# A change to a kernel

A Trainium2 kernel in Tile for eight cores. Each change is traced through the code before it is run; then its result is given, and at the end why.

## The inputs

From the reference program:

~~~python
kernel_name = 'mk_recurrent_d1_jaxref_r4_dee1c3'
_drawn_inputs = setup_float32
def setup_float32(seed: int=0):
    np.random.seed(seed)
    _w = jnp.asarray
    def _L0_attn_setup():
        import jax, jax.numpy as jnp
        import numpy as np
        B, S, H = (4, 512, 512)
        key = jax.random.key(0)
        k1, k2, k3 = jax.random.split(key, 3)
        xav_qkv = float(np.sqrt(6.0 / (H + 3 * H)))
        xav_out = float(np.sqrt(6.0 / (H + H)))
        return {'hidden_states': jax.random.normal(k1, (B, S, H), dtype=jnp.float32), 'w_qkv': jax.random.uniform(k2, (3 * H, H), minval=-xav_qkv, maxval=xav_qkv, dtype=jnp.float32), 'b_qkv': jnp.zeros((3 * H,), dtype=jnp.float32), 'w_out': jax.random.uniform(k3, (H, H), minval=-xav_out, maxval=xav_out, dtype=jnp.float32), 'b_out': jnp.zeros((H,), dtype=jnp.float32)}
    _L0_attn_in = _L0_attn_setup()
    def _L0_ffn_setup():
        import jax, jax.numpy as jnp
        import numpy as np
        TOP_K = 2
        EPS = 1e-06
        key = jax.random.key(0)
        ks = jax.random.split(key, 5)
        B, S, D, E = (4, 512, 512, 8)
        sd = 1.0 / np.sqrt(D)
        return {'x': jax.random.normal(ks[0], (B, S, D), jnp.float32), 'router_w': jax.random.normal(ks[1], (D, E), jnp.float32) * sd, 'router_b': jnp.zeros((E,), jnp.float32), 'expert_w': jax.random.normal(ks[2], (E, D, D), jnp.float32) * sd, 'expert_b': jnp.zeros((E, D), jnp.float32), 'proj_w': jax.random.normal(ks[3], (D, D), jnp.float32) * sd, 'proj_b': jnp.zeros((D,), jnp.float32), 'norm_w': jnp.ones((D,), jnp.float32)}
    _L0_ffn_in = _L0_ffn_setup()
    _d = {'L0_attn_hidden_states': _L0_attn_in['hidden_states'], 'L0_attn_w_qkv': _L0_attn_in['w_qkv'], 'L0_attn_b_qkv': _L0_attn_in['b_qkv'], 'L0_attn_w_out': _L0_attn_in['w_out'], 'L0_attn_b_out': _L0_attn_in['b_out'], 'L0_ffn_router_w': _L0_ffn_in['router_w'], 'L0_ffn_router_b': _L0_ffn_in['router_b'], 'L0_ffn_expert_w': _L0_ffn_in['expert_w'], 'L0_ffn_expert_b': _L0_ffn_in['expert_b'], 'L0_ffn_proj_w': _L0_ffn_in['proj_w'], 'L0_ffn_proj_b': _L0_ffn_in['proj_b'], 'L0_ffn_norm_w': _L0_ffn_in['norm_w']}
    _x0 = _d['L0_attn_hidden_states']
    _d['L0_attn_hidden_states'] = jax.random.normal(jax.random.fold_in(jax.random.key(0), 1), (2, 1024, 512), dtype=_x0.dtype)
    del _x0
    return _d
def setup_float32(seed=0):
    import zlib
    import numpy as np
    out = dict(_drawn_inputs(seed))
    spreads = {'L0_attn_b_qkv': (0.0, 0.1),
     'L0_attn_b_out': (0.0, 0.1),
     'L0_ffn_router_b': (0.0, 0.446),
     'L0_ffn_expert_b': (0.0, 0.8),
     'L0_ffn_proj_b': (0.0, 0.387),
     'L0_ffn_norm_w': (1.0, 0.2)}
    factors = {}
    for name, (base, spread) in spreads.items():
        noise = np.random.default_rng([zlib.crc32(name.encode()), seed]).standard_normal(out[name].shape)
        drawn = base * np.exp(spread * noise) if base else spread * noise
        out[name] = jnp.asarray(drawn.astype(out[name].dtype))
    for name, factor in factors.items():
        out[name] = (out[name] * factor).astype(out[name].dtype)
    return out
def setup_inputs():
    return {k: jnp.asarray(v).astype(jnp.bfloat16) for k, v in setup_float32(0).items()}
~~~

## The kernel

This version passes the check below. Lines that stand in the diff are not repeated here, as marked.

~~~python
import concourse.bass as bass
from concourse import mybir
from concourse.libnrt import (
    PhysicalAddress,
    get_dma_mask_from_physical,
    logical_to_physical_core_id,
)
from concourse.kernels.custom_comms.operand import DstId, remote_transfer
BF = mybir.dt.bfloat16
F32 = mybir.dt.float32
U32 = mybir.dt.uint32
U16 = mybir.dt.uint16
I32 = mybir.dt.int32
ENG = mybir.EngineType
WHY = "counts and prefix sums over the 512 (token, choice) slots of this core"
ACT = mybir.ActivationFunctionType
ALU = mybir.AluOpType
AX = mybir.AxisListType
GROUPS = [list(range(8))]
SC = 1.0 / (512.0 ** 0.5)
def input_shard_spec():
    return {"L0_attn_hidden_states": ("core_a", None, None)}
def send_to_rank0(tc, cc, sem, src, dst_of):
    for arm in tc.SwitchCoreId([mybir.EngineType.Pool], n=128):
        first = arm.logical - arm.logical % 8
        rank = arm.logical % 8
        phys = [logical_to_physical_core_id(first + r, 0, trn_type="TRN2") for r in range(8)]
        masks = [get_dma_mask_from_physical(p, phys[0]) for p in phys]
        pa = PhysicalAddress.from_phys(phys[0])
        if rank == 0:
            cc.wait_entry_barrier(synchronizes=[])
            cc.wait_inc(sem, sum(bin(m).count("1") for m in masks[1:]), acquire=[dst_of(r) for r in range(1, 8)])
        else:
            cc.remote_dma_fused([
                remote_transfer(
                    dst_ids=[DstId(rid=pa.rid, pnc=pa.pnc)],
                    dma_engine_mask=masks[rank],
                    remote_sem=sem.sem,
                    src=src,
                    dst=dst_of(rank),
                )
            ])
def kernel(tc, ins, outs):
    nc = tc.nc
    x = ins["L0_attn_hidden_states"][:, :, :]
    wqkv = ins["L0_attn_w_qkv"][:, :]
    bqkv = ins["L0_attn_b_qkv"][:]
    wo = ins["L0_attn_w_out"][:, :]
    bo = ins["L0_attn_b_out"][:]
    rw = ins["L0_ffn_router_w"][:, :]
    rb = ins["L0_ffn_router_b"][:]
    ew = ins["L0_ffn_expert_w"][:, :, :]
    eb = ins["L0_ffn_expert_b"][:, :]
    pw = ins["L0_ffn_proj_w"][:, :]
    pb = ins["L0_ffn_proj_b"][:]
    nw = ins["L0_ffn_norm_w"][:]
    out = outs[0][:, :, :]
# ... lines 58 to 66 stand in the diff
            uid[0] += 1
# ... lines 68 to 75 stand in the diff
        rbt = ct([128, 8], BF, "rbt")
        xt = [ct([128, 2, 512], BF, f"xt{s}") for s in range(4)]
        xr = x.flatten_outer_dims().rearrange("(s p n) d -> s p n d", p=128, n=2)
        ewt = [ct([128, 4, 512], BF, f"ew{e}") for e in range(8)]
        wqT = ct([128, 4, 512], BF, "wqT")
        wvT = ct([128, 4, 512], BF, "wvT")
        woT = ct([128, 4, 512], BF, "woT")
        wkn = ct([128, 4, 512], BF, "wkn")
        pwt = ct([128, 4, 512], BF, "pwt")
        bor = ct([1, 512], BF, "bor")
        pbt = ct([128, 512], BF, "pbt")
        nwt = ct([128, 512], BF, "nwt")
        def lde(e):
            nc.sync.dma_start(out=ewt[e][:], in_=ew[e].rearrange("(c p) f -> p c f", p=128))
        with tc.manual_schedule():
            nc.scalar.dma_start(out=vrows[:], in_=bqkv.rearrange("(c p) -> c p", p=128))
            nc.scalar.dma_start(out=rwt[:], in_=rw.rearrange("(c p) e -> p c e", p=128))
# ... lines 93 to 105 stand in the diff
            nc.gpsimd.memset(onesq[:], 1.0)
            upper = ct([128, 128], BF, "upper")
            nc.gpsimd.affine_select(
                out=upper[:], in_=onesq[:, 0:128], compare_op=ALU.is_gt, fill=0.0, base=0,
                pattern=[[1, 128]], channel_multiplier=-1)
            def iota(shape, name, pattern, cm):
                t = ct(shape, F32, name)
# ... lines 113 to 120 stand in the diff
            plo = ct([128, 2], F32, "plo")
            ploi = ct([128, 2], I32, "ploi")
# ... lines 123 to 146 stand in the diff
            for t, v in ((pbt, pb), (nwt, nw)):
                nc.sync.dma_start(out=t[:], in_=v.unsqueeze(0).broadcast_to([128, 512]))
            nc.sync.dma_start(out=bor[:], in_=bo.unsqueeze(0))
            nc.sync.dma_start_transpose(out=wvT[:], in_=wqkv[1024:1536, :])
# ... lines 151 to 160 stand in the diff
                nc.vector.bn_stats(st[:], xt[0][:, n, :])
                mv = ct([128, 2], F32, "mv")
                nc.vector.bn_aggr(mv[:], st[:])
                ve = ct([128, 1], F32, "ve")
                nc.vector.tensor_scalar(ve[:], mv[:, 1:2], 1e-5, None, op0=ALU.add)
                rstd = ct([128, 1], F32, "rstd")
                nc.gpsimd.tensor_tensor(rstd[:], ve[:], nhalf[:, 0:1], op=ALU.pow)
                mvs.append(mv)
# ... lines 169 to 178 stand in the diff
                for n in range(2):
                    st = ct([128, 6], F32, "st")
                    nc.vector.bn_stats(st[:], xt[s][:, n, :])
                    sts.append(st)
                for n in range(2):
                    nc.vector.bn_aggr(mv[:, n, :], sts[n][:])
                ve = ct([128, 2], F32, "ve")
# ... lines 186 to 216 stand in the diff
            mi = ct([128, 2, 8], U32, "mi")
            for n in range(2):
# ... lines 219 to 316 stand in the diff
                sme = ct([128, 1], F32, "sme")
                nc.scalar.activation(pe[:], p[:].rearrange("p a b -> p (a b)"), ACT.Exp, bias=nm[:], scale=SC, accum_out=sme[:])
                return pe, sme
            def normal(pe, sme):
                rs = ct([128, 1], F32, "rs")
                nc.vector.reciprocal(rs[:], sme[:])
                pn = ct([128, 1024], BF, "pn")
                nc.vector.tensor_scalar(pn[:], pe[:], rs[:], None, op0=ALU.mult)
# ... lines 325 to 465 stand in the diff
            t = ct([128, b - a], F32, "t")
            nc.vector.tensor_tensor(t[:], p[:], gs[n][:, a:b], op=ALU.mult)
            fin = ct([128, b - a], BF, "fin")
            nc.vector.tensor_tensor(fin[:], t[:], xt[0][:, n, a:b], op=ALU.add)
            return fin
        def store(i):
            n, a, b = pieces[i]
            with tc.If(pid == 0):
                dst = out.flatten_outer_dims().rearrange("(r p n) d -> p r n d", p=128, n=2)
                nc.sync.dma_start(out=dst[:, 0, n, a:b], in_=fins[i][:])
                nc.sync.dma_start(out=dst[:, 1:8, n, a:b], in_=every[i][:])
        tc.hold_ready_signals(GROUPS, behind=hold[0].ins)
        with tc.collective(replica_groups=GROUPS, shared_outs=[t[:] for t in every], sems=len(pieces)) as cc:
            def send(i, fin):
                send_to_rank0(tc, cc, cc.sems[i], fin[:], lambda r: every[i][:, r - 1, :])
            with tc.manual_schedule():
                f0 = outproj(*pieces[0])
            send(0, f0)
            with tc.manual_schedule():
                f1 = outproj(*pieces[1])
                f2 = outproj(*pieces[2])
            send(1, f1)
            send(2, f2)
            fins = [f0, f1, f2]
            for i in range(3):
                store(i)
~~~

## The check

Each version is built for the chip and then run in the instruction-level simulator with its race detector on. The run must end, and the outputs must be finite and agree with the reference within bounds. A version can fail by a data race, a semaphore race, a deadlock, NaN or inf, wrong values, a read of memory that it has not written, or a refusal by the build. The simulator fills memory that was never written with NaN and refuses most reads of bytes that still belong to an earlier tile. Tile gives a tile its slot at its first write; tiles of one tag take their slots in the order in which the code first writes them, while other ready work may be reordered; a deadlock over slots is found when the kernel is built.

## Change 1, to the kernel above

~~~diff
--- before.py
+++ after.py
@@ -58,9 +58,8 @@
     with (
         tc.tile_pool(name="const", bufs=1) as cp,
         tc.tile_pool(name="work", bufs=2) as wk,
-        tc.tile_pool(name="ps", bufs=2, space=bass.MemoryType.PSUM) as ps,
+        tc.tile_pool(name="ps", bufs=4, space=bass.MemoryType.PSUM) as ps,
         tc.tile_pool(name="ps2", bufs=2, space=bass.MemoryType.PSUM) as ps2,
-        tc.tile_pool(name="ps3", bufs=1, space=bass.MemoryType.PSUM) as ps3,
     ):
         uid = [0]
         def ct(shape, dt, name):
@@ -68,8 +67,8 @@
             return cp.tile(shape, dt, name=f"{name}_{uid[0]}")
         def bank(shape, dt=F32):
             return ps.tile(shape, dt, name="b", tag="b")
-        def small(shape, dt=BF):
-            return ps2.tile(shape, dt, name="s", tag="s")
+        def wide(shape=(128, 4, 256), dt=F32):
+            return ps2.tile(list(shape), dt, name="s", tag="s")
         vrows = ct([12, 128], BF, "vrows")
         ebr = ct([128, 512], BF, "ebr")
         rwt = ct([128, 4, 8], BF, "rwt")
@@ -93,13 +92,13 @@
             nc.scalar.dma_start(out=rbt[:], in_=rb.unsqueeze(0).broadcast_to([128, 8]))
             zeros = ct([128, 512], BF, "zeros")
             nc.vector.memset(zeros[:], 0.0)
-            eps = [ps3.tile([128, 2, 256], F32, name=f"eps{i}") for i in range(2)]
+            sl = ct([128, 8, 256, 4], BF, "sl")
+            nc.vector.memset(sl[:].rearrange("p e t f -> p (e t f)").bitcast(F32), 0.0)
             ident = ct([128, 128], BF, "ident")
             nc.gpsimd.memset(ident[:], 0.0)
             nc.gpsimd.affine_select(
                 out=ident[:], in_=ident[:], compare_op=ALU.not_equal, fill=1.0, base=0,
                 pattern=[[-1, 128]], channel_multiplier=1)
-            nc.gpsimd.memset(ebr[:], 0.0)
             nhalf = ct([128, 2], F32, "nhalf")
             nc.gpsimd.memset(nhalf[:], -0.5)
             onesq = ct([128, 256], BF, "onesq")
@@ -113,8 +112,9 @@
                 nc.gpsimd.iota(t[:], pattern=pattern, base=0, channel_multiplier=cm, allow_small_or_imprecise_dtypes=True)
                 return t
             iota8 = iota([128, 8], "iota8", [[1, 8]], 0)
+            win8 = iota([128, 8], "win8", [[256, 8]], 0)
             iota32 = iota([128, 32], "iota32", [[16, 32]], 0)
-            tok = iota([128, 4], "tok", [[0, 2], [128, 2]], 1)
+            tok = iota([128, 4], "tok", [[128, 2], [0, 2]], 1)
             prt = ct([128, 1], I32, "prt")
             nc.gpsimd.iota(prt[:], pattern=[[0, 1]], base=0, channel_multiplier=1)
             qmod = iota([128, 8, 16], "qmod", [[0, 8], [1, 16]], 0)
@@ -123,24 +123,27 @@
             nc.vector.tensor_scalar(ploi[:, 0:1], prt[:], 15, None, op0=ALU.bitwise_and)
             nc.vector.tensor_scalar(ploi[:, 1:2], prt[:], 112, None, op0=ALU.bitwise_and)
             nc.vector.tensor_copy(plo[:], ploi[:])
+            win8b = ct([1, 8], BF, "win8b")
+            nc.vector.tensor_copy(win8b[:], win8[0:1, :])
             sel = ct([128, 128], BF, "sel")
             nc.vector.tensor_scalar(sel[:], qmod[:].rearrange("p a b -> p (a b)"), plo[:, 0:1], None, op0=ALU.is_equal)
             qmodb = ct([128, 128], BF, "qmodb")
             nc.vector.tensor_copy(qmodb[:], qmod[:].rearrange("p a b -> p (a b)"))
             mask8 = ct([128, 8], F32, "mask8")
             nc.vector.tensor_scalar(mask8[:], iota32[:, 0:8], plo[:, 1:2], None, op0=ALU.is_equal)
-            xg = ct([128, 2, 768, 2], BF, "xg")
-            nc.gpsimd.memset(xg[:, :, 512:768, :], 0.0)
+            xg = ct([128, 768, 4], BF, "xg")
+            idx = ct([128, 2, 34], U16, "idx")
+            nc.vector.memset(idx[:], 0)
             warm = ct([128, 2], F32, "warm")
+            for arm in tc.SwitchCoreId([ENG.SP], n=128):
+                nc.sync.dma_start(out=xt[0][:], in_=xr[arm.logical % 4])
             nc.scalar.activation(warm[:], nhalf[:], ACT.Exp)
-        for arm in tc.SwitchCoreId([ENG.SP], n=128):
-            nc.sync.dma_start(out=xt[0][:], in_=xr[arm.logical % 4])
-        with tc.manual_schedule():
             nc.scalar.dma_start_transpose(out=wqT[:], in_=wqkv[0:512, :])
             pid = nc.sync.partition_id()
             for i in range(1, 4):
                 nc.sync.dma_start(out=xt[i][:], in_=xr[bass.ds((pid + i) % 4, 1), :, :, :].rearrange("s p n d -> (s p) n d"))
             nc.sync.dma_start(out=wkn[:], in_=wqkv[512:1024, :].rearrange("(c p) h -> p c h", p=128))
+            nc.gpsimd.memset(ebr[:], 0.0)
             nc.sync.dma_start(out=ebr[0:8, :], in_=eb)
             for e in range(8):
                 lde(e)
@@ -151,10 +154,11 @@
             nc.sync.dma_start(out=pwt[:], in_=pw.rearrange("(c p) f -> p c f", p=128))
             nc.sync.dma_start_transpose(out=woT[:], in_=wo[:, :])
             xn = [ct([128, 2, 512], BF, f"xn{s}") for s in range(4)]
-            xnT = [ct([128, 4, 256], BF, f"xnT{s}") for s in range(4)]
-            x0T = xnT[0]
+            xnT = [None] + [ct([128, 4, 256], BF, f"xnT{s}") for s in range(1, 4)]
+            x0q = ct([128, 256, 4], BF, "x0q")
+            dump = bank([128, 512])
             for i in range(10):
-                nc.tensor.matmul(eps[i % 2][:].rearrange("p a b -> p (a b)"), lhsT=zeros[:, 0:128], rhs=zeros[:], start=True, stop=True)
+                nc.tensor.matmul(dump[:], lhsT=zeros[:, 0:128], rhs=zeros[:], start=True, stop=True)
             mvs, rss = [], []
             for n in range(2):
                 st = ct([128, 6], F32, "st")
@@ -169,10 +173,15 @@
                 rss.append(rstd)
             for n in range(2):
                 nc.vector.tensor_scalar(xn[0][:, n, :], xt[0][:, n, :], mvs[n][:, 0:1], rss[n][:], op0=ALU.subtract, op1=ALU.mult)
-                pt = small([128, 4, 128])
+                pt = bank([128, 4, 128], BF)
                 for c in range(4):
                     nc.tensor.transpose(pt[:, c, :], xn[0][:, n, c * 128:(c + 1) * 128], ident[:])
-                (nc.scalar.copy, nc.vector.tensor_copy)[n](x0T[:, :, n * 128:(n + 1) * 128], pt[:])
+                (nc.scalar.copy, nc.vector.tensor_copy)[n](x0q[:, n * 128:(n + 1) * 128, :].rearrange("p t c -> p c t"), pt[:])
+            nc.gpsimd.memset(xg[:, 512:768, :], 0.0)
+            def x0T(c, t=slice(0, 256)):
+                return x0q[:, t, c]
+            def xT(s, c):
+                return xnT[s][:, c, :] if s else x0q[:, :, c]
             def ln_stats(s):
                 mv = ct([128, 2, 2], F32, "mv")
                 sts = []
@@ -186,31 +195,43 @@
                 nc.vector.tensor_scalar(ve[:], mv[:, :, 1], 1e-5, None, op0=ALU.add)
                 rstd = ct([128, 2], F32, "rstd")
                 nc.gpsimd.tensor_tensor(rstd[:], ve[:], nhalf[:], op=ALU.pow)
-                return mv, rstd
-            def ln_norm(s, mv, rstd):
+                return mv[:, :, 0], rstd
+            def ln_stats_act(s):
+                sm = ct([128, 2, 2], F32, "sm")
                 for n in range(2):
-                    nc.vector.tensor_scalar(xn[s][:, n, :], xt[s][:, n, :], mv[:, n, 0:1], rstd[:, n:n + 1], op0=ALU.subtract, op1=ALU.mult)
-            def ln_norm_act(s, mv, rstd):
-                nb = ct([128, 2], F32, "nb")
-                nc.vector.scalar_tensor_tensor(nb[:], mv[:, :, 0], -1.0, rstd[:], op0=ALU.mult, op1=ALU.mult)
+                    for i, f in enumerate((ACT.Identity, ACT.Square)):
+                        junk = wk.tile([128, 512], BF, name="junk")
+                        nc.scalar.activation(junk[:], xt[s][:, n, :], f, accum_out=sm[:, i, n:n + 1])
+                mean = ct([128, 2], F32, "mean")
+                nc.gpsimd.tensor_scalar(mean[:], sm[:, 0, :], 1.0 / 512, None, op0=ALU.mult)
+                m2 = ct([128, 2], F32, "m2")
+                nc.gpsimd.tensor_tensor(m2[:], mean[:], mean[:], op=ALU.mult)
+                ve = ct([128, 2], F32, "ve")
+                nc.gpsimd.tensor_scalar(ve[:], sm[:, 1, :], 1.0 / 512, 1e-5, op0=ALU.mult, op1=ALU.add)
+                vd = ct([128, 2], F32, "vd")
+                nc.gpsimd.tensor_tensor(vd[:], ve[:], m2[:], op=ALU.subtract)
+                vc = ct([128, 2], F32, "vc")
+                nc.gpsimd.tensor_scalar(vc[:], vd[:], 1e-5, None, op0=ALU.max)
+                rstd = ct([128, 2], F32, "rstd")
+                nc.gpsimd.tensor_tensor(rstd[:], vc[:], nhalf[:], op=ALU.pow)
+                return mean[:], rstd
+            def ln_norm(s, mean, rstd):
                 for n in range(2):
-                    nc.scalar.activation(xn[s][:, n, :], xt[s][:, n, :], ACT.Identity, bias=nb[:, n:n + 1], scale=rstd[:, n:n + 1])
-            def ln_transpose(s):
-                pt = small([128, 4, 256])
+                    nc.vector.tensor_scalar(xn[s][:, n, :], xt[s][:, n, :], mean[:, n:n + 1], rstd[:, n:n + 1], op0=ALU.subtract, op1=ALU.mult)
+            def ln_transpose(s, copy):
+                pt = bank([128, 4, 256], BF)
                 for n in range(2):
                     for c in range(4):
                         nc.tensor.transpose(pt[:, c, n * 128:(n + 1) * 128], xn[s][:, n, c * 128:(c + 1) * 128], ident[:])
-                nc.scalar.copy(xnT[s][:], pt[:])
+                copy(xnT[s][:], pt[:])
             plg = bank([128, 2, 8])
             for n in range(2):
                 for c in range(4):
-                    nc.tensor.matmul(plg[:, n, :], lhsT=x0T[:, c, n * 128:(n + 1) * 128], rhs=rwt[:, c, :], start=c == 0, stop=c == 3)
+                    nc.tensor.matmul(plg[:, n, :], lhsT=x0T(c, slice(n * 128, (n + 1) * 128)), rhs=rwt[:, c, :], start=c == 0, stop=c == 3)
             pv = bank([128, 12], BF)
             nc.tensor.transpose(pv[:], vrows[:], ident[:12, :12])
             vcol = ct([128, 12], F32, "vcol")
             nc.vector.tensor_copy(vcol[:], pv[:])
-            xpair = ct([128, 2, 256, 2], BF, "xpair")
-            nc.gpsimd.tensor_copy(xpair[:].rearrange("p h t j -> p h j t"), x0T[:].rearrange("p (h j) t -> p h j t", j=2))
             lg = ct([128, 2, 8], F32, "lg")
             nc.vector.tensor_tensor(lg[:], plg[:], rbt[:].unsqueeze(1).broadcast_to([128, 2, 8]), op=ALU.add)
             m8 = ct([128, 2, 8], F32, "m8")
@@ -219,98 +240,95 @@
                 nc.vector.max(m8[:, n, :], lg[:, n, :])
             for n in range(2):
                 nc.vector.max_index(mi[:, n, :], m8[:, n, :], lg[:, n, :])
-            dd = ct([128, 2], F32, "dd")
-            nc.vector.tensor_tensor(dd[:], m8[:, :, 0], m8[:, :, 1], op=ALU.subtract)
             mif = ct([128, 2, 2], F32, "mif")
-            nc.vector.tensor_copy(mif[:].rearrange("p k n -> p n k"), mi[:, :, 0:2])
-            eg = mif[:].rearrange("p k n -> p (k n)").unsqueeze(2).broadcast_to([128, 4, 8])
+            nc.vector.tensor_copy(mif[:], mi[:, :, 0:2])
+            eg = mif[:].rearrange("p n k -> p (n k)").unsqueeze(2).broadcast_to([128, 4, 8])
             i8 = iota8[:].unsqueeze(1).broadcast_to([128, 4, 8])
             oh = ct([128, 2, 4, 8], BF, "oh")
             nc.vector.tensor_tensor(oh[:, 0], i8, eg, op=ALU.is_equal)
             nc.vector.tensor_tensor(oh[:, 1], i8, eg, op=ALU.is_gt)
-            mv1, rstd1 = ln_stats(1)
-            nb1 = None
+            dd = ct([128, 2], F32, "dd")
+            nc.vector.tensor_tensor(dd[:], m8[:, :, 0], m8[:, :, 1], op=ALU.subtract)
+            a1 = ln_stats_act(1)
             qT = ct([128, 4, 256], BF, "qT")
             for o in range(4):
                 p = bank([128, 256])
                 for c in range(4):
-                    nc.tensor.matmul(p[:], lhsT=wqT[:, c, o * 128:(o + 1) * 128], rhs=x0T[:, c, :], start=c == 0, stop=c == 3)
+                    nc.tensor.matmul(p[:], lhsT=wqT[:, c, o * 128:(o + 1) * 128], rhs=x0T(c), start=c == 0, stop=c == 3)
                 nc.scalar.activation(qT[:, o, :], p[:], ACT.Identity, bias=vcol[:, o:o + 1])
             th = ct([128, 2], F32, "th")
             nc.scalar.activation(th[:], dd[:], ACT.Tanh, scale=0.5)
-            psl = small([128, 4, 8], F32)
+            psl = bank([128, 2, 4, 8])
             ones128 = onesq[:, 0:128]
-            nc.tensor.matmul(psl[:], lhsT=upper[:], rhs=oh[:, 0], start=True, stop=False, skip_group_check=True)
+            oh0 = oh[:, 0:1]
+            nc.tensor.matmul(psl[:], lhsT=upper[:], rhs=oh0.broadcast_to([128, 2, 4, 8]), start=True, stop=False, skip_group_check=True)
             for g in range(3):
-                nc.tensor.matmul(psl[:, g + 1:4, :], lhsT=ones128, rhs=oh[:, 0, g:g + 1, :].broadcast_to([128, 3 - g, 8]), start=False, stop=False, skip_group_check=True)
+                for i in range(2):
+                    nc.tensor.matmul(psl[:, i, g + 1:4, :], lhsT=ones128, rhs=oh[:, 0, g:g + 1, :].broadcast_to([128, 3 - g, 8]), start=False, stop=False, skip_group_check=True)
             for g in range(4):
-                nc.tensor.matmul(psl[:], lhsT=ones128, rhs=oh[:, 1, g:g + 1, :].broadcast_to([128, 4, 8]), start=False, stop=g == 3, skip_group_check=True)
-            pme = small([1, 2, 8], F32)
+                nc.tensor.matmul(psl[:, 0], lhsT=ones128, rhs=oh[:, 1, g:g + 1, :].broadcast_to([128, 4, 8]), start=False, stop=g == 3, skip_group_check=True)
+            nc.tensor.matmul(psl[:, 1], lhsT=onesq[0:1, 0:128], rhs=win8b[0:1, :].unsqueeze(1).broadcast_to([1, 4, 8]), start=False, stop=True, skip_group_check=True)
+            pme = bank([1, 2, 8])
             for g in range(4):
                 nc.tensor.matmul(pme[:], lhsT=onesq[:, 0:1], rhs=oh[:, :, g, :], start=g == 0, stop=g == 3)
-            ln_norm_act(1, mv1, rstd1)
-            stmp = ct([128, 4, 8], F32, "stmp")
-            nc.vector.tensor_tensor(stmp[:], psl[:], oh[:, 0], op=ALU.mult)
-            slot = ct([128, 4], F32, "slot")
+            a2 = ln_stats(2)
+            ln_norm(1, *a1)
+            stmp = ct([128, 2, 4, 8], F32, "stmp")
+            nc.vector.tensor_tensor(stmp[:], psl[:], oh0.broadcast_to([128, 2, 4, 8]), op=ALU.mult)
+            slot = ct([128, 2, 4], F32, "slot")
             nc.vector.reduce_sum(slot[:], stmp[:], axis=AX.X)
-            sloti = ct([128, 4], I32, "sloti")
+            sloti = ct([128, 2, 4], I32, "sloti")
             nc.vector.tensor_copy(sloti[:], slot[:])
-            lohi = ct([128, 2, 4], I32, "lohi")
+            lohi = ct([128, 2, 2, 4], I32, "lohi")
             nc.vector.tensor_scalar(lohi[:, 0], sloti[:], 15, None, op0=ALU.bitwise_and)
-            nc.vector.tensor_scalar(lohi[:, 1], sloti[:], 496, None, op0=ALU.bitwise_and)
-            lohf = ct([128, 2, 4], F32, "lohf")
+            nc.vector.tensor_scalar(lohi[:, 1], sloti[:], 2032, None, op0=ALU.bitwise_and)
+            lohf = ct([128, 2, 2, 4], F32, "lohf")
             nc.vector.tensor_copy(lohf[:], lohi[:])
-            lo, hi = lohf[:, 0, :], lohf[:, 1, :]
             ohlo = ct([128, 4, 128], BF, "ohlo")
             for g in range(4):
-                nc.vector.tensor_scalar(ohlo[:, g, :], qmodb[:], lohf[:, 0, g:g + 1], None, op0=ALU.is_equal)
+                nc.vector.tensor_scalar(ohlo[:, g, :], qmodb[:], lohf[:, 0, 0, g:g + 1], None, op0=ALU.is_equal)
             ohhi = ct([128, 4, 32], BF, "ohhi")
-            nc.vector.tensor_tensor(ohhi[:], iota32[:].unsqueeze(1).broadcast_to([128, 4, 32]), hi.unsqueeze(2).broadcast_to([128, 4, 32]), op=ALU.is_equal)
+            nc.vector.tensor_tensor(ohhi[:], iota32[:].unsqueeze(1).broadcast_to([128, 4, 32]), lohf[:, 1, 0, :].unsqueeze(2).broadcast_to([128, 4, 32]), op=ALU.is_equal)
             tokhi = ct([128, 4, 32], BF, "tokhi")
             nc.vector.tensor_tensor(tokhi[:], ohhi[:], tok[:].unsqueeze(2).broadcast_to([128, 4, 32]), op=ALU.mult)
             back = ct([128, 2, 4, 8], BF, "back")
             m84 = mask8[:].unsqueeze(1).broadcast_to([128, 4, 8])
-            nc.vector.tensor_tensor(back[:, 0], m84, hi.unsqueeze(2).broadcast_to([128, 4, 8]), op=ALU.mult)
-            nc.vector.tensor_tensor(back[:, 1], m84, lo.unsqueeze(2).broadcast_to([128, 4, 8]), op=ALU.mult)
-            meta = ct([1, 2, 8], I32, "meta")
-            nc.vector.tensor_scalar(meta[:, 0, :], pme[:, 0, :], 1.0, None, op0=ALU.max)
-            nc.vector.tensor_copy(meta[:, 1, :], pme[:, 1, :])
-            pix = small([128, 2, 32], F32)
+            for i in range(2):
+                nc.vector.tensor_tensor(back[:, i], m84, lohf[:, i, 1, :].unsqueeze(2).broadcast_to([128, 4, 8]), op=ALU.mult)
+            pix = bank([128, 2, 32])
             for g in range(4):
                 nc.tensor.matmul(pix[:, 0, :], lhsT=ohlo[:, g, :], rhs=tokhi[:, g, :], start=g == 0, stop=g == 3, skip_group_check=True)
             for i in range(2):
                 nc.tensor.matmul(pix[:, 1, :], lhsT=sel[:], rhs=back[:, i].rearrange("p a b -> p (a b)"), start=i == 0, stop=i == 1, skip_group_check=True)
-            idx = ct([128, 2, 32], U16, "idx")
-            nc.vector.tensor_scalar(idx[:], pix[:], 2.0, None, op0=ALU.mult)
-            for h in range(2):
-                nc.gpsimd.indirect_copy(xg[:, h, 0:512, :], xpair[:, h, :, :], idx[:, 0, :], i_know_this_is_slow=True)
+            nc.vector.tensor_scalar(idx[:, :, 0:32], pix[:], 4.0, None, op0=ALU.mult)
+            nc.gpsimd.indirect_copy(xg[:, 0:512, :], x0q[:], idx[:, 0, 0:32], i_know_this_is_slow=True)
+            meta = ct([1, 2, 8], I32, "meta")
+            nc.vector.tensor_scalar(meta[:, 0, :], pme[:, 0, :], 1.0, None, op0=ALU.max)
+            nc.vector.tensor_copy(meta[:, 1, :], pme[:, 1, :])
             w = ct([128, 2, 2], F32, "w")
-            nc.vector.tensor_scalar(w[:, 0, :], th[:], 0.5, 0.5, op0=ALU.mult, op1=ALU.add)
-            nc.vector.tensor_scalar(w[:, 1, :], th[:], -0.5, 0.5, op0=ALU.mult, op1=ALU.add)
-            mv2, rstd2 = ln_stats(2)
-            ln_transpose(1)
+            nc.vector.tensor_scalar(w[:, :, 0], th[:], 0.5, 0.5, op0=ALU.mult, op1=ALU.add)
+            nc.vector.tensor_scalar(w[:, :, 1], th[:], -0.5, 0.5, op0=ALU.mult, op1=ALU.add)
+            ln_transpose(1, nc.scalar.copy)
             qpT = ct([128, 4, 256], BF, "qpT")
             for o in range(4):
                 p = bank([128, 256])
                 for c in range(4):
                     nc.tensor.matmul(p[:], lhsT=wkn[:, c, o * 128:(o + 1) * 128], rhs=qT[:, c, :], start=c == 0, stop=c == 3)
                 nc.scalar.copy(qpT[:, o, :], p[:])
-            mv3, rstd3 = ln_stats(3)
-            ln_norm(2, mv2, rstd2)
-            ln_transpose(2)
-            ln_norm(3, mv3, rstd3)
-            ln_transpose(3)
-            def score(n):
-                p = small([128, 4, 256], F32)
-                for s in range(4):
-                    for c in range(4):
-                        nc.tensor.matmul(p[:, s, :], lhsT=qpT[:, c, n * 128:(n + 1) * 128], rhs=xnT[s][:, c, :], start=c == 0, stop=c == 3)
-                return p
-            def rowmax(p):
-                mx = ct([128, 1], F32, "mx")
-                nc.vector.reduce_max(mx[:], p[:].rearrange("p a b -> p (a b)"), axis=AX.X)
+            ln_norm(2, *a2)
+            a3 = ln_stats(3)
+            ln_transpose(2, nc.scalar.copy)
+            ln_norm(3, *a3)
+            def score(p, n, s):
+                for c in range(4):
+                    nc.tensor.matmul(p[:, s, :], lhsT=qpT[:, c, n * 128:(n + 1) * 128], rhs=xT(s, c), start=c == 0, stop=c == 3)
+            def half_max(mx, p, h):
+                nc.vector.reduce_max(mx[:, h:h + 1], p[:, 2 * h:2 * h + 2, :].rearrange("p a b -> p (a b)"), axis=AX.X)
+            def negmax(mx):
+                m = ct([128, 1], F32, "m")
+                nc.vector.tensor_tensor(m[:], mx[:, 0:1], mx[:, 1:2], op=ALU.max)
                 nm = ct([128, 1], F32, "nm")
-                nc.vector.tensor_scalar(nm[:], mx[:], -SC, None, op0=ALU.mult)
+                nc.vector.tensor_scalar(nm[:], m[:], -SC, None, op0=ALU.mult)
                 return nm
             def expo(p, nm):
                 pe = ct([128, 1024], BF, "pe")
@@ -325,141 +343,164 @@
                 return pn
             pT = [ct([128, 8, 128], BF, f"pT{n}") for n in range(2)]
             def ptrans(n, pn):
-                pt = small([128, 8, 128])
+                pt = bank([128, 8, 128], BF)
                 for j in range(8):
                     nc.tensor.transpose(pt[:, j, :], pn[:, j * 128:(j + 1) * 128], ident[:])
                 nc.vector.tensor_copy(pT[n][:], pt[:])
-            xe = [ct([128, 2, 256, 2], BF, f"xe{e}") for e in range(8)]
-            sl = ct([128, 2, 768, 2], BF, "sl")
-            slb = ct([128, 2, 512, 2], BF, "slb")
-            srs = [nc.tensor.shape_register(i) for i in range(24)]
+            xe = [ct([128, 256, 4], BF, f"xe{e}") for e in range(8)]
+            slb = [ct([128, 258, 4], BF, f"slb{n}") for n in range(2)]
+            pes = [nc.tensor.shape_register(i) for i in range(24)]
+            acs = [nc.scalar.shape_register(i) for i in range(16)]
+            U = (1, 1)
             def load_counts():
                 _, cnt = nc.values_load_multi_w_load_instructions(
                     meta[0:1, 0, :], engines=[ENG.PE], min_val=1, max_val=256, skip_runtime_bounds_check_because=WHY)
                 for e in range(8):
                     nc.tensor.move_shape(
-                        [srs[2 * e], srs[2 * e + 1], srs[16 + e]],
-                        [[(2, cnt[e]), (1, 1), (1, 1), (1, 1)], [(1, cnt[e]), (1, 1), (1, 1), (1, 1)], [(0, cnt[e]), (1, 1), (1, 1), (1, 1)]])
-            def load_offsets(engine):
+                        [pes[3 * e], pes[3 * e + 1], pes[3 * e + 2]],
+                        [[(4, cnt[e]), U, U, U], [(1, cnt[e]), U, U, U], [(0, cnt[e]), U, U, U]])
+            def load_counts_act():
+                _, cnt = nc.values_load_multi_w_load_instructions(
+                    meta[0:1, 0, :], engines=[ENG.Activation], min_val=1, max_val=256, skip_runtime_bounds_check_because=WHY)
+                for e in range(8):
+                    nc.scalar.move_shape(
+                        [acs[2 * e], acs[2 * e + 1]],
+                        [[(1, cnt[e]), (256, 4), U, U], [(4, cnt[e]), (1, 4), U, U]])
+            def load_offsets():
                 _, off = nc.values_load_multi_w_load_instructions(
-                    meta[0:1, 1, :], engines=[engine], min_val=0, max_val=512, skip_runtime_bounds_check_because=WHY)
+                    meta[0:1, 1, :], engines=[ENG.DVE], min_val=0, max_val=512, skip_runtime_bounds_check_because=WHY)
                 return off
             def spread(e, off):
-                nc.vector.tensor_copy(xe[e][:], xg[:, :, bass.ds(off[e], 256), :])
-            def expert(e, h, off):
-                p = eps[e % 2]
-                for j in range(2):
-                    f = 2 * h + j
-                    o = p[:, j, :].shape_from_register(srs[2 * e + 1])
-                    nc.tensor.matmul(o, lhsT=ebr[:, f * 128:(f + 1) * 128], rhs=ident[:, e:e + 1].broadcast_to([128, 256]).shape_from_register(srs[16 + e]), start=True, stop=False, skip_group_check=True)
+                nc.vector.tensor_copy(xe[e][:], xg[:, bass.ds(off[e], 256), :])
+            def expert(e):
+                p = wide()
+                for f in range(4):
+                    o = p[:, f, :].shape_from_register(pes[3 * e + 1])
+                    nc.tensor.matmul(o, lhsT=ebr[:, f * 128:(f + 1) * 128], rhs=ident[:, e:e + 1].broadcast_to([128, 256]).shape_from_register(pes[3 * e + 2]), start=True, stop=False, skip_group_check=True)
                     for c in range(4):
-                        nc.tensor.matmul(o, lhsT=ewt[e][:, c, f * 128:(f + 1) * 128], rhs=xe[e][:, c // 2, :, c % 2].shape_from_register(srs[2 * e]), start=False, stop=c == 3, skip_group_check=True)
-                nc.scalar.activation(sl[:, h, bass.ds(off[e], 256), :].rearrange("p t j -> p j t"), p[:], ACT.Silu)
-            def gather_back(h):
-                return nc.gpsimd.indirect_copy(slb[:, h, :, :], sl[:, h, 0:512, :], idx[:, 1, :], i_know_this_is_slow=True)
-            def proj(n, k):
-                p = eps[k][:].rearrange("p a b -> p (a b)") if n else bank([128, 512])[:]
-                t = slice((2 * k + n) * 128, (2 * k + n + 1) * 128)
-                for c in range(4):
-                    nc.tensor.matmul(p, lhsT=slb[:, c // 2, t, c % 2], rhs=pwt[:, c, :], start=c == 0, stop=c == 3)
-                return p
-            def yadd(n, pa, pb_):
-                u = ct([128, 512], F32, "u")
-                nc.vector.scalar_tensor_tensor(u[:], pa, w[:, 0, n:n + 1], xbs[n][:], op0=ALU.mult, op1=ALU.add)
+                        nc.tensor.matmul(o, lhsT=ewt[e][:, c, f * 128:(f + 1) * 128], rhs=xe[e][:, :, c].shape_from_register(pes[3 * e]), start=False, stop=c == 3, skip_group_check=True)
+                nc.scalar.activation(
+                    sl[:, e].rearrange("p t f -> p f t").shape_from_register(acs[2 * e + 1]),
+                    p[:].shape_from_register(acs[2 * e]), ACT.Silu)
+            def gather_back(n):
+                return nc.gpsimd.indirect_copy(
+                    slb[n][:], sl[:].rearrange("p e t f -> p (e t) f"),
+                    idx[:, 1, n * 16:n * 16 + 17], i_know_this_is_slow=True)
+            wbs = ct([128, 2, 2, 128], BF, "wbs")
+            def weights_rows():
+                wd = ct([128, 2, 2, 128], BF, "wd")
+                for n in range(2):
+                    for k in range(2):
+                        nc.gpsimd.tensor_scalar(wd[:, n, k, :], ident[:], w[:, n, k:k + 1], None, op0=ALU.mult)
+                return wd
+            def weights_rows2(wd):
+                p = bank([128, 512])
+                nc.tensor.matmul(p[:], lhsT=ones128, rhs=wd[:].rearrange("p n k t -> p (n k t)"), start=True, stop=True)
+                nc.vector.tensor_copy(wbs[:].rearrange("p n k t -> p (n k t)"), p[:])
+            cb = ct([128, 2, 128, 4], BF, "cb")
+            def combine(n):
+                tm = wk.tile([128, 2, 128, 4], BF, name="tm")
+                nc.vector.tensor_tensor(tm[:], slb[n][:, 0:256, :].rearrange("p (k t) f -> p k t f", k=2), wbs[:, n].unsqueeze(3).broadcast_to([128, 2, 128, 4]), op=ALU.mult)
+                nc.vector.tensor_tensor(cb[:, n], tm[:, 0], tm[:, 1], op=ALU.add)
+            xbs, ys, rrs, gs = {}, {}, {}, {}
+            def xbias(n):
+                xb = ct([128, 512], BF, "xb")
+                nc.gpsimd.tensor_tensor(xb[:], xn[0][:, n, :], pbt[:], op=ALU.add)
+                xbs[n] = xb
+            def proj(n):
+                p = bank([128, 512])
+                for c in range(4):
+                    nc.tensor.matmul(p[:], lhsT=cb[:, n, :, c], rhs=pwt[:, c, :], start=c == 0, stop=c == 3)
                 y = ct([128, 512], F32, "y")
-                nc.vector.scalar_tensor_tensor(y[:], pb_, w[:, 1, n:n + 1], u[:], op0=ALU.mult, op1=ALU.add)
-                return y
-            rrs, gs = {}, {}
-            def gate_square(n, y):
+                nc.vector.tensor_tensor(y[:], p[:], xbs[n][:], op=ALU.add)
+                ys[n] = y
+            def gate_square(n):
                 ss = ct([128, 1], F32, "ss")
                 junk = wk.tile([128, 512], BF, name="junk")
-                nc.scalar.activation(junk[:], y[:], ACT.Square, accum_out=ss[:])
+                nc.scalar.activation(junk[:], ys[n][:], ACT.Square, accum_out=ss[:])
                 ms = ct([128, 1], F32, "ms")
                 nc.gpsimd.tensor_scalar(ms[:], ss[:], 1.0 / 512, 1e-6, op0=ALU.mult, op1=ALU.add)
                 rr = ct([128, 1], F32, "rr")
                 nc.gpsimd.tensor_tensor(rr[:], ms[:], nhalf[:, 0:1], op=ALU.pow)
                 rrs[n] = rr
-            def gate_g(n, y):
+            def gate_g(n):
                 z = ct([128, 512], F32, "z")
-                nc.vector.scalar_tensor_tensor(z[:], y[:], rrs[n][:], nwt[:], op0=ALU.mult, op1=ALU.mult)
+                nc.vector.scalar_tensor_tensor(z[:], ys[n][:], rrs[n][:], nwt[:], op0=ALU.mult, op1=ALU.mult)
                 g = ct([128, 512], F32, "g")
                 nc.scalar.activation(g[:], z[:], ACT.Silu)
                 gs[n] = g
             cT = ct([128, 4, 256], BF, "cT")
             vT = ct([128, 4, 256], BF, "vT")
             def ctx(n, copy):
-                t = slice(n * 128, (n + 1) * 128)
-                for c in range(4):
-                    p = small([128, 128], F32)
+                p = bank([128, 4, 128])
+                for c in range(4):
                     for j in range(8):
-                        nc.tensor.matmul(p[:], lhsT=xn[j // 2][:, j % 2, c * 128:(c + 1) * 128], rhs=pT[n][:, j, :], start=j == 0, stop=j == 7)
-                    copy(cT[:, c, t], p[:])
+                        nc.tensor.matmul(p[:, c, :], lhsT=xn[j // 2][:, j % 2, c * 128:(c + 1) * 128], rhs=pT[n][:, j, :], start=j == 0, stop=j == 7)
+                copy(cT[:, :, n * 128:(n + 1) * 128], p[:])
             def values(n):
-                t = slice(n * 128, (n + 1) * 128)
+                p = bank([128, 4, 128])
                 for o in range(4):
-                    p = small([128, 128], F32)
                     for c in range(4):
-                        nc.tensor.matmul(p[:], lhsT=wvT[:, c, o * 128:(o + 1) * 128], rhs=cT[:, c, t], start=c == 0, stop=c == 3)
-                    nc.vector.tensor_scalar(vT[:, o, t], p[:], vcol[:, 8 + o:9 + o], None, op0=ALU.add)
+                        nc.tensor.matmul(p[:, o, :], lhsT=wvT[:, c, o * 128:(o + 1) * 128], rhs=cT[:, c, n * 128:(n + 1) * 128], start=c == 0, stop=c == 3)
+                nc.vector.tensor_tensor(vT[:, :, n * 128:(n + 1) * 128], p[:], vcol[:, 8:12].unsqueeze(2).broadcast_to([128, 4, 128]), op=ALU.add)
+            s0, s1 = wide(), wide()
+            mx0, mx1 = ct([128, 2], F32, "mx"), ct([128, 2], F32, "mx")
+            score(s0, 0, 0)
+            score(s0, 0, 1)
+            half_max(mx0, s0, 0)
+            ln_transpose(3, nc.scalar.copy)
+            score(s0, 0, 2)
+            score(s0, 0, 3)
+            half_max(mx0, s0, 1)
+            nm0 = negmax(mx0)
+            pe0, l0 = expo(s0, nm0)
+            for s in range(4):
+                score(s1, 1, s)
+                if s % 2:
+                    half_max(mx1, s1, s // 2)
+            nm1 = negmax(mx1)
+            pe1, l1 = expo(s1, nm1)
+            nc.scalar.activation(warm[:], nhalf[:], ACT.Silu)
+            load_counts_act()
             load_counts()
-            s0 = score(0)
-            s1 = score(1)
-            m0 = rowmax(s0)
-            pe0, l0 = expo(s0, m0)
-            m1 = rowmax(s1)
-            pe1, l1 = expo(s1, m1)
-            nc.scalar.activation(warm[:], nhalf[:], ACT.Silu)
-            offv = load_offsets(ENG.DVE)
-            offa = load_offsets(ENG.Activation)
-            spread(0, offv)
-            spread(1, offv)
-            expert(0, 0, offa)
-            expert(1, 0, offa)
+            wd = weights_rows()
+            xbias(0)
+            xbias(1)
             pn0 = normal(pe0, l0)
-            spread(2, offv)
-            spread(3, offv)
+            off = load_offsets()
+            spread(0, off)
+            spread(1, off)
+            ptrans(0, pn0)
+            expert(0)
             pn1 = normal(pe1, l1)
-            expert(2, 0, offa)
-            expert(3, 0, offa)
+            ctx(0, nc.vector.tensor_copy)
+            expert(1)
+            weights_rows2(wd)
+            spread(2, off)
+            expert(2)
+            spread(3, off)
+            ptrans(1, pn1)
+            expert(3)
             for e in range(4, 8):
-                spread(e, offv)
-            ptrans(0, pn0)
-            ptrans(1, pn1)
-            expert(4, 0, offa)
-            expert(5, 0, offa)
-            expert(6, 0, offa)
-            expert(7, 0, offa)
+                spread(e, off)
+                expert(e)
             gather_back(0)
-            xbs = []
-            for n in range(2):
-                xb = ct([128, 512], BF, "xb")
-                nc.vector.tensor_tensor(xb[:], xn[0][:, n, :], pbt[:], op=ALU.add)
-                xbs.append(xb)
-            expert(0, 1, offa)
-            expert(1, 1, offa)
-            ctx(0, nc.vector.tensor_copy)
-            expert(2, 1, offa)
-            expert(3, 1, offa)
+            hold = [gather_back(1)]
+            ctx(1, nc.scalar.copy)
             values(0)
-            expert(4, 1, offa)
-            expert(5, 1, offa)
-            ctx(1, nc.vector.tensor_copy)
-            expert(6, 1, offa)
-            expert(7, 1, offa)
-            hold = [gather_back(1)]
+            combine(0)
+            proj(0)
+            gate_square(0)
             values(1)
-            ys = {}
-            for n in range(2):
-                pa = proj(n, 0)
-                pb_ = proj(n, 1)
-                ys[n] = yadd(n, pa, pb_)
-                gate_square(n, ys[n])
-            for n in range(2):
-                gate_g(n, ys[n])
+            combine(1)
+            proj(1)
+            gate_g(0)
+            gate_square(1)
+            gate_g(1)
         pieces = [(0, 0, 512), (1, 0, 256), (1, 256, 512)]
         every = [ct([128, 7, b - a], BF, f"ev{i}") for i, (n, a, b) in enumerate(pieces)]
         def outproj(n, a, b):
-            p = small([128, b - a], F32)
+            p = bank([128, b - a])
             nc.tensor.matmul(p[:], lhsT=onesq[0:1, 0:128], rhs=bor[:, a:b], start=True, stop=False)
             for c in range(4):
                 nc.tensor.matmul(p[:], lhsT=vT[:, c, n * 128:(n + 1) * 128], rhs=woT[:, c, a:b], start=False, stop=c == 3)
~~~

### Trace

1. Hunks in order.
- Pools: `ps` goes to 4 bufs, `ps3` goes, and `small` becomes `wide` (tag "s", 2 bufs).
- `eps` goes. `sl` becomes [128,8,256,4], zeroed. The `ebr` memset moves.
- `win8`, `win8b`; `tok` pattern swapped to (n,k); `xg` [128,768,4]; `idx` [128,2,34], zeroed; the `SwitchCoreId` load now sits inside `manual_schedule`.
- `x0q` replaces `xnT[0]` and `xpair`; `dump` takes the warm-up matmuls.
- `ln_stats_act` is new; `ln_norm` takes a mean.
- Routing: `psl` has two planes, and `lohi`, `back`, `idx` follow; one forward gather.
- Experts: one call per expert, shape registers on ACT, two gathers back, then `combine` before `proj`.
- `ctx` and `values` use one bank each; a new issue order; `outproj` uses `bank`.

2. PSUM space. Tag "b" is at most `[128,512]` fp32 = 2048 bytes, and `[128,4,256]` or `[128,8,128]` bf16 is 2048 too: 4 banks. `wide` is 4·256·4 = 4096 bytes, two slots: 4 banks. The sum is 8 of 8 banks, exactly full, and `ps3` is gone from the `with`. It fits.

3. SBUF. The large tiles in KiB: `ewt` 32, five weights 20, `xt` 8, `xn` 8, `sl` 16, `xe` 16, `every` 14, `xg` 6, `xnT` 6, `y`/`z`/`g` 12, `pe`/`pn`/`pT` 12, `slb` about 4, `tm` 4, `qT`/`qpT`/`cT`/`vT` 8. That is about 166, and the visible rest about 25. The usable figure in the Trainium skill's SBUF page is about 208, so the visible sum is well under it.

4. Slots of tag "b". Does any tile need a slot whose holder is last used later in the program? `plg` and `pv` are live together, then `vcol` and `lg` read them before `q0`. `psl` and `pme` are live together, then `pme` and `pix`: `pme` now lives until `meta`, after `idx`. `ln_transpose(1)` is first written after both `meta` reads. `dump` is written and never read, so it is released after its tenth matmul. Later `pt`, `ctx`, `values`, `proj` are each consumed soon after. No cycle.

5. Slots of tag "s". `s0, s1 = wide(), wide()` take slots at first write. `expert(0)` needs `s0`'s slot: its last read is `expo(s0, nm0)`, earlier in the code. `expert(1)` needs `s1`'s, last read by `expo(s1, nm1)`, also earlier. `expert(2)` waits for the Silu of `expert(0)`. Each wait points backward.

6. Accumulation bits. In `score`, s=0 and s=1 share a bank, and `start` for s=1 clears bits over it. The PSUM page says bits and not data are cleared, and the s=0 group has finished by then. The f pairs in `expert`, the c slices in `ctx` and the o slices in `values` also run whole groups in turn. `psl` has two planes open together: one `start=True` matmul covers all 64 columns, and everything after it is `start=False`, so both planes keep accumulating.
`half_max(mx0, s0, 0)` reads the first bank while later matmuls write the second.

7. Routing values. Plane 0 is rank within earlier slots plus lower-expert counts, 0..511. Plane 1 replaces the lower-expert count by `win8b`, 256·e up to 1792, exact in bf16. Rank inside an expert is at most 255 for 256 tokens, so a slot is at most 2047. Mask 2032 keeps 127·16 at most, exact in bf16 in `back`. `pix` adds lo (i=0) and hi (i=1), and ×4 gives at most 8188, which U16 holds. For plane 0, 2032 acts like the old 496.

8. Group order. `mif` is now [n,k], so g = 2n+k. `tok` with `[[128,2],[0,2]]` gives 128·n+p for that g: g=0 and 1 give p, g=2 and 3 give 128+p. `w[:, :, 0]` and `w[:, :, 1]` match [n,k]. Column g·8+b of `pix[:,1]`, partition p, holds the slot for token 16b+p%16, so the unwrapped list is g·128+t. `gather_back(0)` starts at column 0 (g=0,1), `gather_back(1)` at 16 (g=2,3). `"p (k t) f -> p k t f"` agrees.

9. The 258 rows. 17 columns hold 272 indices. For n=1 the slice is 16:33, and column 32 is not written by `idx[:, :, 0:32]`; is it uninitialised? `nc.vector.memset(idx[:], 0)` writes it, so rows 256 and 257 read element 0. `combine` takes `0:256`. Whether the builder accepts 272 indices for 258 rows is not on the page; 17 is the smallest column count for 258. Scaling by 4 with rows of 4 parallels the old 2 with rows of 2.

10. Forward data. `xg` rows 0..511 come from the gather and 512..767 from the gpsimd memset; `bass.ds(off[e], 256)` with off at most 512 ends at 768. `xe[e][:, :, c]` with register step (4, cnt) walks 4·255 at most. GpSimd here touches only SBUF, as the PSUM page requires: `x0q`, `idx`, `sm`, `w`, `xn[0]` are all SBUF.

11. Shape registers on ACT. In `pes` the first pair is innermost. `acs[2e]` = (1,cnt),(256,4) on `p`: t innermost, f step 256. `acs[2e+1]` = (4,cnt),(1,4) on `sl[:, e]` rearranged "p f t": t step 4, f step 1. Both count cnt·4 in the same order. ACT therefore reads only PSUM columns the matmuls wrote with the same cnt. Unwritten rows of `sl` are zero by the memset: 8192 bf16 as 4096 fp32. Every gathered row is valid. `load_counts_act` precedes all experts. That ACT accepts `move_shape` as PE does is plausible but not shown.

12. LayerNorm on ACT. `sm[:,0,:]` is the sum, `sm[:,1,:]` the sum of squares, in fp32 accumulators. Variance is E[x²]+1e-5−mean², floored at 1e-5, then pow −0.5: finite. `ln_stats(2)` returns `mv[:, :, 0]`, and `mean[:, n:n+1]` is [128,1]. `junk` has two slots, written by ACT and unread.

13. Combine. `wd[p,n,k,t]` is ident·w, and ones128 sums it over p to w[t] on every partition. `weights_rows2` precedes `combine`. Projection is linear, so weighting first gives the old y with `xbs` added, plus bf16 rounding of `wd`, `tm` and `cb`. The access patterns have three free dims. `cb[:, n, :, c]` matches `pwt[:, c, :]`.

14. Moved lines. The `ebr` memset still precedes the DMA into rows 0..8 and depends by the tile. `x0T` is now a function, and all visible uses call it. `small`, `eps` and `rowmax` have no visible use left. `SwitchCoreId` within `manual_schedule` is a new nesting; nothing printed shows a prohibition or permission, so some build risk remains.

15. Forecast. No certain fault emerges. The riskiest new access is the second gather's column 32, closed by `nc.vector.memset(idx[:], 0)`, with the ACT register walk next, closed by the equal counts in `acs`. Residual risk is a build refusal over the nesting or the gather's 258 rows. The version should pass.

Verdict before the run: it passes the check (chance of passing: 71 in 100).

### Result

The version passed the check.

## Why change 1 passed

A near version read memory that it had not written, or went out of bounds:

~~~text
concourse.bass_interp.WorkerFailure: Worker process crashed during simulation: 1 (exit code 1), 2 (exit code 1), 3 (exit code 1), 4 (exit code 1), 5 (exit code 1), 6 (exit code 1), 7 (exit code 1), 8 (exit code 1)
Worker 1 raised RuntimeError: Attempt to read data for sbuf tensor sl_109_598 (id: 118) accessed memory that's partially uninitialized
(The other workers' errors are in this exception's `raised`, and on stderr.)
~~~

From that version to this one:

~~~diff
--- before.py
+++ after.py
@@ -93,4 +93,6 @@
             zeros = ct([128, 512], BF, "zeros")
             nc.vector.memset(zeros[:], 0.0)
+            sl = ct([128, 8, 256, 4], BF, "sl")
+            nc.vector.memset(sl[:].rearrange("p e t f -> p (e t f)").bitcast(F32), 0.0)
             ident = ct([128, 128], BF, "ident")
             nc.gpsimd.memset(ident[:], 0.0)
@@ -134,7 +136,6 @@
             nc.vector.memset(idx[:], 0)
             warm = ct([128, 2], F32, "warm")
-        for arm in tc.SwitchCoreId([ENG.SP], n=128):
-            nc.sync.dma_start(out=xt[0][:], in_=xr[arm.logical % 4])
-        with tc.manual_schedule():
+            for arm in tc.SwitchCoreId([ENG.SP], n=128):
+                nc.sync.dma_start(out=xt[0][:], in_=xr[arm.logical % 4])
             nc.scalar.activation(warm[:], nhalf[:], ACT.Exp)
             nc.scalar.dma_start_transpose(out=wqT[:], in_=wqkv[0:512, :])
@@ -348,5 +349,4 @@
                 nc.vector.tensor_copy(pT[n][:], pt[:])
             xe = [ct([128, 256, 4], BF, f"xe{e}") for e in range(8)]
-            sl = ct([128, 8, 256, 4], BF, "sl")
             slb = [ct([128, 258, 4], BF, f"slb{n}") for n in range(2)]
             pes = [nc.tensor.shape_register(i) for i in range(24)]
~~~

The easiest place to break is the backward gather. `gather_back(n)` gives `indirect_copy` the whole of `sl[:].rearrange("p e t f -> p (e t) f")` as source, 2048 rows of 4. The Silu in `expert` writes only `cnt[e]` of each expert's 256 rows, through `acs[2 * e + 1]`. The counts sum to 512, or slightly more when `ALU.max` raises a zero to 1, so most of `sl` is never written by ACT.

`nc.vector.memset(sl[:].rearrange("p e t f -> p (e t f)").bitcast(F32), 0.0)` writes all 8192 bf16 elements, as 4096 fp32, before any expert runs.

The near version allocated `sl` just before `slb` and had no memset. Its message names `sl` as "partially uninitialized". It does not name the instruction; the reader is likely `gather_back(0)`, the first read of `sl` in program order. The deciding rule comes from the message: a read like this gather's fails if the memory it accesses is partly unwritten.

By the code, the indexed rows were written even there. Each slot is 256·e plus a rank below `cnt[e]`, and the padding entries for n=1 name row 0, which expert 0 always writes because its count is at least 1. The memset therefore likely serves the check's view of the whole source rather than the values. The near version on a chip: not run.

The trace in hindsight. The forecast was right. Step 11 decided it: "Unwritten rows of `sl` are zero by the memset". Step 15 nevertheless ranked column 32 of `idx` as the riskiest access; the message of the near run names `sl`, the source of both gathers.

Step 14 is false in "the DMA into rows 0..8": `ebr[0:8, :]` is rows 0 to 7.

Step 11's "the first pair is innermost" was a guess, since each `pes` shape has a single pair other than (1, 1).

The pass settles, for build and simulator, the open doubts about ACT's `move_shape`, the 272 indices for 258 rows, and the nested `SwitchCoreId`.

To carry over. When a producer writes a run-time count of rows and a gather takes the whole buffer as its source, check that something writes the remaining rows first: in the near version the simulator refused the read though the indices name only written rows.
